# A change to a kernel

A Trainium2 kernel in raw Bass. Each change is traced through the code before it is run; then its result is given, and at the end why.

## The inputs

The reference program's inputs, by name, type and shape:

~~~text
x: float32 [4, 512, 256]
ctx_1024: float32 [4, 64, 256]
L0_attn_lambdas: float32 [6, 1, 1, 256]
L0_attn_k_A: float32 [256, 64]
L0_attn_k_B: float32 [64, 256]
L0_attn_g_A: float32 [256, 128]
L0_attn_g_B: float32 [128, 256]
L0_attn_w_A: float32 [256, 64]
L0_attn_w_B: float32 [64, 256]
L0_attn_w_miu: float32 [1, 1, 256]
L0_attn_a_A: float32 [256, 64]
L0_attn_a_B: float32 [64, 256]
L0_attn_a_time: float32 [1, 1, 256]
L0_attn_x_A: float32 [256, 192]
L0_attn_x_B: float32 [6, 32, 256]
L0_attn_x_miu: float32 [1, 1, 256]
L0_attn_x_time: float32 [4, 64]
L0_attn_gn_gamma: float32 [256]
L0_attn_gn_beta: float32 [256]
L0_attn_rW: float32 [256, 256]
L0_attn_kW: float32 [256, 256]
L0_attn_vW: float32 [256, 256]
L0_attn_oW: float32 [256, 256]
L0_xattn_Wq: float32 [16, 256, 16]
L0_xattn_bq: float32 [16, 16]
L0_xattn_Wk: float32 [16, 256, 16]
L0_xattn_bk: float32 [16, 16]
L0_xattn_Wv: float32 [16, 256, 16]
L0_xattn_bv: float32 [16, 16]
L0_xattn_Wo: float32 [256, 256]
L0_xattn_bo: float32 [256]
L0_ffn_Wg: float32 [256, 8]
L0_ffn_bg: float32 [8]
L0_ffn_W1: float32 [8, 256, 1024]
L0_ffn_W2: float32 [8, 256, 1024]
L0_ffn_W3: float32 [8, 1024, 256]
L1_attn_in_proj_w: float32 [4, 256, 1024]
L1_attn_conv_w: float32 [4, 512, 4]
L1_attn_conv_b: float32 [4, 512]
L1_attn_x_proj_w: float32 [4, 512, 48]
L1_attn_dt_proj_w: float32 [4, 16, 512]
L1_attn_dt_proj_b: float32 [4, 512]
L1_attn_A_log: float32 [4, 512, 16]
L1_attn_D: float32 [4, 512]
L1_attn_out_proj_w: float32 [4, 512, 256]
L1_attn_ln_w: float32 [4, 256]
L1_attn_ln_b: float32 [4, 256]
L1_xattn_fm_w: float32 [16, 16]
L1_xattn_fm_b: float32 [16]
L1_xattn_fc_w: float32 [256, 512]
L1_xattn_fc_b: float32 [256]
L1_ffn_ln1_g: float32 [256]
L1_ffn_ln1_b: float32 [256]
L1_ffn_w1: float32 [1024, 256]
L1_ffn_b1: float32 [1024]
L1_ffn_ln2_g: float32 [1024]
L1_ffn_ln2_b: float32 [1024]
L1_ffn_w2: float32 [256, 1024]
L1_ffn_b2: float32 [256]
~~~

## The kernel

This version passes the check below. Parts that the changes do not touch are left out, as marked.

~~~python
from contextlib import ExitStack
import numpy as np
import concourse.bass as bass
from concourse import mybir
F32 = mybir.dt.float32
BF16 = mybir.dt.bfloat16
U32 = mybir.dt.uint32
I32 = mybir.dt.int32
ALU = mybir.AluOpType
ACT = mybir.ActivationFunctionType
AX = mybir.AxisListType
ds, ts = bass.ds, bass.ts
P = 128
B, T, D = 4, 512, 256
TOK = B * T
NT = TOK // P
TPB = T // P
DC = D // P
LN_EPS = 1e-5
class Steps:
    def __init__(self, sem, names, before=0):
        self.sem, self.names, self.next, self.before = sem, names.split(), 0, before
# ... lines 23 to 27 left out
    def at(self, name, turn=0):
        return self.sem, (turn + self.before) * len(self.names) + self.names.index(name) + 2
    def done(self, turn=0):
# ... lines 31 to 34 left out
    def sb(name, shape, dt=F32):
        return ctx.enter_context(nc.sbuf_tensor(name, shape, dt))
    def pb(name, shape, dt=F32):
        return ctx.enter_context(nc.psum_tensor(name, shape, dt))
    def sem(name):
        return ctx.enter_context(nc.semaphore(name))
# ... lines 41 to 44 left out
def begin(eng, *steps):
    for s in steps:
        eng.sem_inc(s.sem, 1 + s.before * len(s.names))
def full(t):
    return t[tuple(slice(None) for _ in t.shape)]
# ... lines 50 to 52 left out
    sb, pb, sem = memory(nc, ctx)
    m = Shared()
    m.x = sb("x", [P, NT, D])
    m.ident = sb("ident", [P, P])
# ... lines 57 to 72 left out
    sb, pb, sem = memory(nc, ctx)
# ... lines 74 to 82 left out
    at = np.arange(width)
# ... lines 84 to 133 left out
LN_VECTOR, LN_SCALAR = "lnstats lnmean lneps lnrstd lnout", "lnsqrt"
class ln_buffers:
    def __init__(self, sb, name, n):
        self.n = n
        self.stats, self.mv = sb(f"{name}_stats", [P, n, 6]), sb(f"{name}_mv", [P, n, 2])
        self.sd, self.rstd = sb(f"{name}_sd", [P, n]), sb(f"{name}_rstd", [P, n])
def ln_vector(nc, v, m, dve, act, turn, ln, src, dst, eps=LN_EPS, pre="ln"):
    ln_statistics(nc, v, m, dve, turn, ln, src, eps, pre)
    ln_normalise(nc, v, dve, act, turn, ln, src, dst, pre)
def ln_statistics(nc, v, m, dve, turn, ln, src, eps=LN_EPS, pre="ln"):
# ... lines 144 to 153 left out
def ln_normalise(nc, v, dve, act, turn, ln, src, dst, pre="ln"):
# ... lines 155 to 160 left out
def ln_scalar(nc, a, dve, act, turn, ln, pre="ln"):
    a.wait_ge(*dve.at(pre + "eps", turn))
    nc.scalar.activation(ln.sd[:, :], ln.sd[:, :], ACT.Sqrt).then_inc(*act(pre + "sqrt"))
# ... lines 164 to 176 left out
def rwkv_features(nc, g, m):
    with ExitStack() as ctx:
        sb, pb, sem = memory(nc, ctx)
# ... lines 180 to 189 left out
        xs = sb("rf_xs", [P, TPB, D])
        xT = sb("rf_xT", [P, DC, T + 1])
# ... lines 192 to 203 left out
        bank = [pb(f"rf_p{i}", [P, 512]) for i in range(8)]
        weights_in, x_staged = sem("rf_weights_in"), sem("rf_x_staged")
        zeroed = sem("rf_zeroed")
        signal = lambda name, steps: Steps(sem(f"rf_{name}"), steps, 2)
# ... lines 208 to 274 left out
                    nc.vector.scalar_tensor_tensor(wide(yw), wide(yw), 0.0, wide(e1), ALU.max, ALU.add).then_inc(*dve_t("sp"))
# ... lines 276 to 487 left out
def rwkv_scan(nc, g, m):
# ... lines 489 to 492 left out
    with ExitStack() as ctx:
        sb, pb, sem = memory(nc, ctx)
# ... lines 495 to 508 left out
        S = sb("rs_S", [P, NCH + 1, DC, N1])
# ... lines 510 to 515 left out
        bank = [pb(f"rs_p{i}", [P, 512]) for i in range(8)]
# ... lines 517 to 520 left out
        signal = lambda name, steps: Steps(sem(f"rs_{name}"), steps, 1)
        each = lambda name: " ".join(f"{name}{h}" for h in heads) + " "
# ... lines 523 to 527 left out
        dvf, acf = signal("vector_f", "cum dif left right base end"), signal("scalar_f", "ep em")
        pes, dvs, acs = signal("tensor_s", "s0 s1 s2 s3 y"), signal("vector_s", "s0 s1 s2 s3 carry"), signal("scalar_s", "y")
# ... lines 530 to 541 left out
        with nc.Block() as block:
# ... lines 543 to 705 left out
            def _(t):
# ... lines 707 to 735 left out
                def body(it, state=True):
# ... lines 737 to 775 left out
                    for q in range(NCH):
                        s = slice(CH * q, CH * q + CH)
                        for h in heads:
                            hp, po = half[h]
                            hc = slice(h * N1, (h + 1) * N1)
# ... lines 781 to 801 left out
        sb, pb, sem = memory(nc, ctx)
# ... lines 803 to 805 left out
        gn, ln = ln_buffers(sb, "ro_gn", NG), ln_buffers(sb, "ro_ln", TPB)
# ... lines 807 to 809 left out
        bank = [pb(f"ro_p{i}", [P, 512]) for i in range(4)]
        weights_in = sem("ro_weights_in")
        signal = lambda name, steps: Steps(sem(f"ro_{name}"), steps, 1)
# ... lines 813 to 896 left out
HC = H2 // DC
def cross_attention(nc, g, m):
    UN = TPB * DC
    NPAIR = HC // 2
    NE = 4
    LAG = 3
    with ExitStack() as ctx:
        sb, pb, sem = memory(nc, ctx)
# ... lines 905 to 912 left out
        xs = sb("ca_xs", [P, TPB, D])
        xT, qT = sb("ca_xT", [P, DC, T]), sb("ca_qT", [P, DC, T])
# ... lines 915 to 918 left out
        mx, sm = sb("ca_mx", [P, NE, HC]), sb("ca_sm", [P, NE, HC])
        E, A = sb("ca_E", [P, NE, HC, SK]), sb("ca_A", [P, NE, HC, SK])
        aT = sb("ca_aT", [P, DC, NPAIR, T])
        oT = sb("ca_oT", [P, DC, T])
        ln = ln_buffers(sb, "ca_ln", TPB)
        bank = [pb(f"ca_p{i}", [P, 512]) for i in range(8)]
        context_in, weights_in = sem("ca_context_in"), sem("ca_weights_in")
        us = range(UN)
        signal = lambda name, steps: Steps(sem(f"ca_{name}"), steps, 1)
# ... lines 928 to 952 left out
                    nc.gpsimd.tensor_copy(xs[:, :, :], m.x[:, ds(TPB * b, TPB), :]).then_inc(*pool_h("xs"))
# ... lines 954 to 984 left out
                    def at(u):
                        a.wait_ge(*pe_u.at(f"at{u}", b))
                        tl, c = u // DC, u % DC
                        nc.scalar.activation(aT[:, c, :, tl * P:(tl + 1) * P], bank[6 + u % 2][:, :].rearrange("p (j n) -> p j n", j=NPAIR), ACT.Copy).then_inc(*act_u(f"at{u}"))
# ... lines 989 to 1089 left out
                    def at(u):
                        t.wait_ge(*pool_u.at(f"nm{u}", b))
                        if u == 0:
                            t.wait_ge(*dve_t.at("res", b - 1))
                        if u >= 2:
                            t.wait_ge(*act_u.at(f"at{u - 2}", b))
                        for j in range(NPAIR):
                            i = nc.tensor.transpose(bank[6 + u % 2][:, j * P:(j + 1) * P], A[:, u % NE, 2 * j:2 * j + 2, :].rearrange("p h s -> p (h s)"), m.ident[:, :])
                        i.then_inc(*pe_u(f"at{u}"))
# ... lines 1099 to 1137 left out
def expert_memory(nc, ctx, m):
    sb, pb, sem = memory(nc, ctx)
    m.rows_in = nc.dram_tensor("expert_rows", [SLOTS, D], F32, kind="Internal").ap()
    m.rows_out = nc.dram_tensor("expert_results", [SLOTS + 1, D], F32, kind="Internal").ap()
# ... lines 1142 to 1145 left out
    m.w_in = [sem(f"me_w_in{e}") for e in range(NE5)]
# ... lines 1147 to 1149 left out
def moe_route(nc, g, m):
    with ExitStack() as ctx:
        sb, pb, sem = memory(nc, ctx)
# ... lines 1153 to 1155 left out
        first = sb("mr_first", [P, E8, NT])
        expert = sb("mr_expert", [P, NT, E8])
        xs, xT = sb("mr_xs", [P, TPB, D]), sb("mr_xT", [P, DC, T])
# ... lines 1159 to 1163 left out
        before, seq = sb("mr_before", [P, E8, NT]), sb("mr_seq", [P, NT, E8])
        tot = sb("mr_tot", [P, E8, NT])
        pick = sb("mr_pick", [P, 2, NT, E8])
        pos, over, slot = sb("mr_pos", [P, 2, NT]), sb("mr_over", [P, 2, NT]), sb("mr_slot", [P, 2, NT])
        bank = [pb(f"mr_p{i}", [P, 512]) for i in range(4)]
# ... lines 1169 to 1174 left out
        act2 = Steps(sem("mr_scalar2"), "exp")
        dve2 = Steps(sem("mr_vector2"), "top topi topf hot label tot scan before seq pick pos over cap slot1 slot2 slot "
                     "idx diff one w1 w2")
        with nc.Block() as block:
# ... lines 1179 to 1194 left out
                    nc.gpsimd.tensor_copy(xs[:, :, :], m.x[:, ds(TPB * b, TPB), :]).then_inc(*pool("xs"))
# ... lines 1196 to 1225 left out
            def _(v):
# ... lines 1227 to 1229 left out
                tt, tsc = nc.vector.tensor_tensor, nc.vector.tensor_scalar
# ... lines 1231 to 1268 left out
                nc.vector.tensor_reduce(full(pos), full(pick), AX.X, ALU.add).then_inc(*dve2("pos"))
# ... lines 1270 to 1288 left out
def moe_experts(nc, g, m):
    NE, FC = NE5, FC5
    disp, outs, W12, W3, w_in = m.rows_in, m.rows_out, m.W12, m.W3, m.w_in
    TURNS = E8 // NE
    with ExitStack() as ctx:
        sb, pb, sem = memory(nc, ctx)
# ... lines 1295 to 1300 left out
        ln = ln_buffers(sb, "me_ln", TPB)
        bank = [pb(f"me_p{i}", [P, 512]) for i in range(8)]
# ... lines 1303 to 1309 left out
        dve2 = Steps(sem("me_vector2"), "y1 y2 " + LN_VECTOR)
        act2 = Steps(sem("me_scalar2"), LN_SCALAR)
        idx = lambda k, i: bass.IndirectOffsetOnAxis(ap=m.slot[:, k, i:i + 1], axis=0)
        with nc.Block() as block:
# ... lines 1314 to 1340 left out
            def _(a):
# ... lines 1342 to 1344 left out
                with a.Fori(0, TURNS) as i:
                    for e in es:
# ... lines 1347 to 1362 left out
                        nc.scalar.activation(oe[e][0:CT[2][1], 2, :], bank[7][0:CT[2][1], 0:D], ACT.Copy).then_inc(*act(f"o{e}"))
# ... lines 1364 to 1370 left out
            def _(v):
                begin(v, dve, dve2)
                with v.Fori(0, TURNS) as i:
# ... lines 1374 to 1379 left out
                v.wait_ge(*dve.turns(TURNS))
                stt = nc.vector.scalar_tensor_tensor
                for b in range(B):
# ... lines 1383 to 1390 left out
                    ln_vector(nc, v, m, dve2, act2, b, ln, x, x)
            @block.tensor
            def _(t):
                begin(t, pe)
                with t.Fori(0, TURNS) as i:
                    for e in es:
# ... lines 1397 to 1402 left out
                        for c in range(DC):
                            for q, (s0, n) in enumerate(CT):
                                s = nc.tensor.transpose(bank[c][:, s0:s0 + n], xe[e][0:n, q, c * P:(c + 1) * P], m.ident[0:n, 0:n])
                        s.then_inc(*pe(f"xT{e}"))
                        t.wait_ge(w_in[e], 48 * i + 48)
# ... lines 1408 to 1422 left out
        sb, pb, sem = memory(nc, ctx)
# ... lines 1424 to 1429 left out
NL6, DI, DSTATE, DCONV, DTR = 4, 512, 16, 4, 16
MC = DI // P
SPLIT = 8
SU, CU = DSTATE // SPLIT, 2
NBUF, NBC = 4, 3
def mamba(nc, g, m):
    TURNS = NL6 * B
    UN = SPLIT * MC // CU
    us = range(UN)
    assert MC == B
    with ExitStack() as ctx:
        sb, pb, sem = memory(nc, ctx)
        scratch = nc.dram_tensor("mamba_BC", [TURNS, 2 * DSTATE, T], F32, kind="Internal").ap()
        stash = nc.dram_tensor("mamba_x", [P, NT, D], F32, kind="Internal").ap()
        in_w, out_w = sb("mb_in_w", [P, DC, 2 * DI]), sb("mb_out_w", [P, MC, D])
        xp_w, dt_w = sb("mb_xp_w", [P, MC, DTR + 2 * DSTATE]), sb("mb_dt_w", [DTR, DI])
        convd, diagD = sb("mb_convd", [P, MC * DCONV, P]), sb("mb_diagD", [P, MC, P])
        colv = sb("mb_columns", [P, NL6 * MC, 2])
# ... lines 1448 to 1454 stand in the diff
        yg0, yg1 = sb("mb_yg0", [P, 2, CU, T]), sb("mb_yg1", [P, CU, T])
        poly, lnv = sb("mb_poly", [P, MC, T]), sb("mb_lnv", [P, MC, T])
        z = upad[:, :, DCONV - 1:]
        pr = sb("mb_pr", [DTR + 2 * DSTATE, T])
# ... lines 1459 to 1473 stand in the diff
        per = lambda *names: " ".join(f"{n}{k}{c}" for k in us for c in "ab" for n in names)
# ... lines 1475 to 1486 stand in the diff
        def sz(turn, c):
            return sz1[:, turn % 2, c - CU, :] if c >= CU else sz0[:, c, :]
        def yg(turn, c):
            return yg1[:, c - CU, :] if c >= CU else yg0[:, turn % 2, c, :]
        def buffer(k, it):
            return BC[(UN * it + k) % NBC]
        def layer(turn):
            return turn // B
        def tiles(turn, i=0, n=TPB):
            at = TPB * (turn % B) + i
            return m.x[:, at:at + n, :]
        def row(turn, i):
            return m.x[:, TPB * (turn % B) + i, :]
        def colj(j, c, k):
            return colv[:, MC * layer(j) + c, k:k + 1]
        with nc.Block() as block:
            @block.sync
            def _(sp):
                def input_weights(l):
                    sp.dma_start(full(in_w), g["L1_attn_in_proj_w"][l].rearrange("(c p) n -> p c n", p=P)).then_inc(iw_in, 16)
                    sp.dma_start(full(convd), g["mamba_taps"][l]).then_inc(cw_in, 16)
                def skips(l):
                    sp.dma_start(full(diagD), g["mamba_skips"][l]).then_inc(dd_in, 16)
                def feature_weights(l):
                    sp.dma_start(full(xp_w), g["L1_attn_x_proj_w"][l].rearrange("(c p) n -> p c n", p=P)).then_inc(w_in, 16)
                    sp.dma_start(full(dt_w), g["L1_attn_dt_proj_w"][l]).then_inc(w_in, 16)
                def tail_weights(l):
                    sp.dma_start(full(out_w), g["L1_attn_out_proj_w"][l].rearrange("(c p) n -> p c n", p=P)).then_inc(ow_in, 16)
                def affine_weights(l):
                    sp.dma_start(full(lnw), g["L1_attn_ln_w"][l:l + 1, :].rearrange("o n -> (o n)").partition_broadcast(P)).then_inc(lw_in, 16)
                    sp.dma_start(full(lnb), g["L1_attn_ln_b"][l:l + 1, :].rearrange("o n -> (o n)").partition_broadcast(P)).then_inc(lw_in, 16)
                def load_bc(k, it):
                    e = k % HALF
                    src = scratch[it:it + 1, :, :].rearrange("o (x n) t -> (o x) n t", x=2)[:, SU * e:SU * (e + 1), :].partition_broadcast(P)
                    sp.dma_start(full(buffer(k, it)), src).then_inc(bc_in[(UN * it + k) % NBC], 16)
                def store_bc(j):
                    sp.wait_ge(*acf.at("pr", j))
                    sp.dma_start(scratch[j:j + 1, :, :].rearrange("o n t -> (o n) t"), pr[DTR:, :]).then_inc(bc_out, 16)
                for dst, src in ((full(A), g["L1_attn_A_log"].rearrange("l (c p) n -> p (l c) n", p=P)),
                                 (full(colv), g["mamba_columns"])):
                    sp.dma_start(dst, src).then_inc(all_in, 16)
# ... lines 1528 to 1530 left out
                sp.dma_start(stash, full(m.x)).then_inc(stashed, 16)
                store_bc(0)
                sp.wait_ge(bc_out, 16)
                for k in range(NBC):
                    load_bc(k, 0)
                for it in range(TURNS):
                    j, l = it + 1, layer(it)
                    more, ending = j < TURNS, l + 1 < NL6
                    for k in range(NBC, UN):
                        kb, tb = before(k, it, NBC)
                        sp.wait_ge(*pos.at(f"hc{kb}b", tb))
# ... lines 1542 to 1545 left out
                        if k == 8 and it % B == 1:
                            sp.wait_ge(*pot.at("lb", B * l - 1))
# ... lines 1548 to 1550 left out
                        if k == 11 and it % B == 2 and ending:
                            sp.wait_ge(*ppf.at("d3", j))
                            feature_weights(l + 1)
                        if k == 13 and it % B == 2 and ending:
                            sp.wait_ge(*ppf.at("z3", j))
                            input_weights(l + 1)
                        if k == 13 and it % B == 3 and ending:
                            sp.wait_ge(*pps.at("D1", it))
                            skips(l + 1)
                    if more:
                        sp.wait_ge(bc_out, 16 * j + 16)
                        for k in range(NBC):
# ... lines 1563 to 1572 stand in the diff
            @block.gpsimd
            def _(po):
                tt = nc.gpsimd.tensor_tensor
                begin(po, pof, pos, pot)
                nc.gpsimd.memset(upad[:, :, 0:DCONV - 1], 0.0)
                for i in range(2):
                    s = nc.gpsimd.memset(dA[i][:, :, :, 0:1], 0.0)
                s.then_inc(prepared, 1)
                def large_part(j):
# ... lines 1582 to 1588 stand in the diff
                    po.wait_ge(*pof.at("pl", j))
                    tt(delta[:, j % 2, :, :], full(lnv), full(poly), ALU.add).then_inc(*pof("dl"))
                def rate_input(j):
                    po.wait_ge(*pof.at("dl", j))
                    tt(full(poly), delta[:, j % 2, :, :], u[:, j % 2, :, :], ALU.mult).then_inc(*pof("du"))
                def affine(turn):
                    spread = lambda r: r[:, :].rearrange("p (o n) -> p o n", o=1).broadcast_to([P, TPB, D])
                    po.wait_ge(*dvt.at("lnrstd", turn))
                    for i in range(TPB):
                        s = nc.gpsimd.tensor_scalar(row(turn, i), row(turn, i), ln.mv[:, i, 0:1], ln.rstd[:, i:i + 1], ALU.subtract, ALU.mult)
                    s.then_inc(*pot("ln"))
                    po.wait_ge(lw_in, 32 * layer(turn) + 32)
                    po.wait_ge(*pot.at("ln", turn))
# ... lines 1602 to 1611 stand in the diff
                        for c, part in enumerate("ab"):
                            po.wait_ge(*dvs.at(f"sc{k}{part}", it))
                            hk = h[k % NBUF][:, c, :, :]
                            tt(hk, hk, buffer(k, it)[:, 1, :, :], ALU.mult).then_inc(*pos(f"hc{k}{part}"))
                        if it + 1 < TURNS and k == 10:
                            large_part(it + 1)
                        if it + 1 < TURNS and k == 11:
                            small_part(it + 1)
                        if it + 1 < TURNS and k == 12:
                            rate_sum(it + 1)
                        if it + 1 < TURNS and k == 13:
                            rate_input(it + 1)
# ... lines 1624 to 1638 stand in the diff
                        i = av(xT[:, c, :], bank[c][:, :], ACT.Copy)
                    i.then_inc(*acf("xT"))
                def copy_u(j, c):
                    if c == 0:
                        a.wait_ge(*pof.at("pl", j - 1))
                    a.wait_ge(*ppf.at(f"u{c}", j))
                    av(upad[:, c, DCONV - 1:], bank[c % 2][:, :], ACT.Copy).then_inc(*acf(f"u{c}"))
                def silu_u(j, c):
                    if c == 0:
                        a.wait_ge(*pps.at("D1", j - 2))
                        a.wait_ge(*pof.at("du", j - 2))
                    a.wait_ge(*ppf.at(f"v{c}", j))
                    av(u[:, j % 2, c, :], bank[c % 2][:, :], ACT.Silu, bias=colj(j, c, CB)).then_inc(*acf(f"v{c}"))
                def silu_z(j, c):
                    a.wait_ge(*(dvg.at("gate1", j - 2) if c >= CU else dvg.at("gate0", j - 1)))
                    a.wait_ge(*ppf.at(f"z{c}", j))
                    av(sz(j, c), bank[c % 2][:, :], ACT.Silu).then_inc(*acf(f"z{c}"))
                def copy_pr(j):
                    a.wait_ge(*ppf.at("pr", j))
                    a.wait_ge(bc_out, 16 * j)
                    av(pr[:, :], bank[0][0:DTR + 2 * DSTATE, :], ACT.Copy).then_inc(*acf("pr"))
                def softplus1(j, cs):
                    if cs[0] == 0:
                        a.wait_ge(*acs.at(f"dA{UN - 1}b", j - 2))
                        a.wait_ge(*pof.at("du", j - 2))
                    for c in cs:
                        a.wait_ge(*ppf.at(f"d{c}", j))
                        av(z[:, c, :], bank[1 - c % 2][:, :], ACT.Abs, bias=colj(j, c, DTB))
                        av(delta[:, j % 2, c, :], bank[1 - c % 2][:, :], ACT.Relu, bias=colj(j, c, DTB)).then_inc(*acf(f"d{c}"))
                def softplus2(j):
                    a.wait_ge(*acf.at("d3", j))
                    av(z, z, ACT.Exp, scale=-1.0).then_inc(*acf("ze"))
                    a.wait_ge(*acf.at("ze", j))
                    a.wait_ge(*pof.at("dl", j - 1))
                    av(full(lnv), z, ACT.Ln, bias=1.0).then_inc(*acf("ln"))
                    a.wait_ge(*acf.at("ln", j))
                    av(full(lnv), full(lnv), ACT.Relu, bias=shift[:, 0:1]).then_inc(*acf("mx"))
# ... lines 1676 to 1684 stand in the diff
                    for c, part in enumerate("ab"):
                        a.wait_ge(*dvs.at(f"bx{kb}{part}", tb))
                        av(du[c][:, :], poly[:, half * CU + c, :], ACT.Copy).then_inc(*acd(f"du{half}{part}"))
# ... lines 1688 to 1710 stand in the diff
                    for k in us:
                        e, half = k % HALF, k // HALF
                        if k == 0:
                            a.wait_ge(*pof.at("dl", it))
                        kb, tb = before(k, it, 2)
                        for c, part in enumerate("ab"):
                            a.wait_ge(*dvs.at(f"sc{kb}{part}", tb))
                            for s in range(SU):
                                mc, n = half * CU + c, e * SU + s
                                i = av(dA[k % 2][:, c, s, 1:], delta[:, it % 2, mc, 1:], ACT.Exp, scale=A[:, MC * layer(it) + mc, n:n + 1])
                            i.then_inc(*acs(f"dA{k}{part}"))
# ... lines 1722 to 1732 left out
                            copy_pr(j)
                        if more and k == 8:
                            softplus1(j, (0, 1))
                        if more and k == 9:
                            softplus1(j, (2, 3))
                            softplus2(j)
                        if more and k in (11, 12):
                            silu_z(j, 2 * k - 22)
# ... lines 1741 to 1752 stand in the diff
                flat = lambda t: t.rearrange("p s t -> p (s t)")
                begin(v, dvf, dvs, dvg, dvt, dve2)
                v.wait_ge(prepared, 2)
                nc.vector.memset(shift[:, 0:1], -float(np.log1p(SMALL)))
                nc.vector.memset(shift[:, 1:2], -(3.0 ** 0.5) / 4.0)
                nc.vector.memset(shift[:, 2:3], LN_EPS)
                nc.vector.memset(shift[:, 3:4], 13.0 / 16.0)
                tsc(full(A), full(A), -1.0, None, ALU.mult).then_inc(prepared, 1)
                v.wait_ge(prepared, 3)
                def clip(j):
                    v.wait_ge(*acf.at("ln", j))
                    tsc(z, z, SMALL, None, ALU.min).then_inc(*dvf("zs"))
                def gate(it, half):
                    v.wait_ge(*pps.at(f"y{HALF * half + HALF - 1}", it))
                    v.wait_ge(*ppt.at("out", it - 2))
                    v.wait_ge(*acf.at("z3", it))
                    for c in range(CU):
                        i = tt(yg(it, half * CU + c), ybank[c][:, :], sz(it, half * CU + c), ALU.mult)
                    i.then_inc(*dvg(f"gate{half}"))
                def residual(turn):
                    v.wait_ge(*ppt.at("out", turn))
                    v.wait_ge(stashed, 16)
                    for half in range(2):
                        xv = tiles(turn, 2 * half, 2)
                        i = tt(xv, bank[half][:, :].rearrange("p (t n) -> p t n", t=2), xv, ALU.add)
                    i.then_inc(*dvt("res"))
                    v.wait_ge(*dvt.at("res", turn))
                    v.wait_ge(*pot.at("ln", turn - 1))
                    for i in range(TPB):
                        s = nc.vector.bn_stats(ln.stats[:, i, :], row(turn, i))
                    s.then_inc(*dvt("lnstats"))
                    v.wait_ge(*dvt.at("lnstats", turn))
                    for i in range(TPB):
                        s = nc.vector.bn_aggr(ln.mv[:, i, :], ln.stats[:, i, :])
                    s.then_inc(*dvt("lnmean"))
# ... lines 1788 to 1794 stand in the diff
                    for k in us:
                        half = k // HALF
                        kb, tb = before(k, it, NBUF)
                        v.wait_ge(*pps.at(f"y{kb}", tb))
                        wait_bc(v, k, it)
                        for c, part in enumerate("ab"):
                            kp, tp = (k, it) if c else before(k, it, 1)
                            if k % HALF == 0:
                                v.wait_ge(*acd.at(f"du{half}{part}", it))
                            v.wait_ge(*dvs.at(f"sc{kp}{'ab'[1 - c]}", tp))
                            tt(full(bx), du[c][:, :].rearrange("p (o t) -> p o t", o=1).broadcast_to([P, SU, T]),
                               buffer(k, it)[:, 0, :, :], ALU.mult).then_inc(*dvs(f"bx{k}{part}"))
                            v.wait_ge(*dvs.at(f"bx{k}{part}", it))
                            v.wait_ge(*acs.at(f"dA{k}{part}", it))
                            nc.vector.tensor_tensor_scan(flat(h[k % NBUF][:, c, :, :]), flat(dA[k % 2][:, c, :, :]), flat(full(bx)), 0.0,
                                                         ALU.mult, ALU.add).then_inc(*dvs(f"sc{k}{part}"))
                        if it and k == 0:
                            gate(it - 1, 1)
                        if k == HALF:
                            gate(it, 0)
                        if more and k == 9:
                            clip(j)
                        if it and k == 13:
# ... lines 1818 to 1848 stand in the diff
                def u_part(j, c):
                    if c == 0:
                        t.wait_ge(iw_in, 16 * layer(j) + 16)
                    t.wait_ge(*acf.at(f"u{c - 2}" if c >= 2 else "xT", j))
                    inner(bank[c % 2], c * P).then_inc(*ppf(f"u{c}"))
                def conv_part(j, c):
                    if c == 0:
                        t.wait_ge(cw_in, 16 * layer(j) + 16)
                    t.wait_ge(*acf.at(f"v{c - 2}" if c >= 2 else "u3", j))
                    product(nc, bank[c % 2][:, :], [(convd[:, c * DCONV + k, :], upad[:, c, k:k + T]) for k in range(DCONV)]).then_inc(*ppf(f"v{c}"))
                def z_part(j, c):
                    t.wait_ge(*acf.at(f"z{c - 2}" if c >= 2 else "d3", j))
                    inner(bank[c % 2], DI + c * P).then_inc(*ppf(f"z{c}"))
                def projection(j):
                    t.wait_ge(*acf.at("v3", j))
                    t.wait_ge(w_in, 32 * layer(j) + 32)
                    product(nc, bank[0][0:DTR + 2 * DSTATE, :], [(xp_w[:, c, :], u[:, j % 2, c, :]) for c in range(MC)]).then_inc(*ppf("pr"))
                def rate(j, cs):
                    for c in cs:
                        t.wait_ge(*acf.at(f"d{c - 2}" if c >= 2 else "pr", j))
                        mm(bank[1 - c % 2][:, :], dt_w[:, c * P:(c + 1) * P], pr[0:DTR, :], start=True, stop=True).then_inc(*ppf(f"d{c}"))
                def out(turn, free):
                    t.wait_ge(*dvg.at("gate1", turn))
                    t.wait_ge(*free)
                    t.wait_ge(ow_in, 16 * layer(turn) + 16)
                    for q in range(TPB):
                        i = product(nc, bank[q // 2][:, (q % 2) * D:(q % 2 + 1) * D],
                                    [(yg(turn, c)[:, q * P:(q + 1) * P], out_w[:, c, :]) for c in range(MC)])
                    i.then_inc(*ppt("out"))
                x_part(0)
                for c in range(MC):
                    u_part(0, c)
                for c in range(MC):
                    conv_part(0, c)
                projection(0)
                rate(0, range(MC))
                for c in range(MC):
                    z_part(0, c)
                x_part(1)
                for it in range(TURNS):
                    j = it + 1
                    more = j < TURNS
                    for k in us:
                        e, half = k % HALF, k // HALF
                        if e == 0:
                            t.wait_ge(*(dvg.at("gate0", it) if half else dvg.at("gate1", it - 1)))
                            t.wait_ge(dd_in, 16 * layer(it) + 16)
                            for c in range(CU):
                                i = mm(ybank[c][:, :], diagD[:, half * CU + c, :], u[:, it % 2, half * CU + c, :], start=True, stop=False)
                            i.then_inc(*pps(f"D{half}"))
                        for c, part in enumerate("ab"):
                            t.wait_ge(*pos.at(f"hc{k}{part}", it))
                            for s in range(SU):
                                i = mm(ybank[c][:, :], m.ident[:, :], h[k % NBUF][:, c, s, :], start=False, stop=e == HALF - 1 and s == SU - 1)
                        i.then_inc(*pps(f"y{k}"))
# ... lines 1904 to 1911 left out
                        if more and k == 5:
                            rate(j, (0, 1))
                        if more and k == 6:
                            rate(j, (2, 3))
# ... lines 1916 to 1918 left out
                        if it and k == 10:
                            out(it - 1, acf.at("z3", j if more else it))
                        if j + 1 < TURNS and k == 13:
                            x_part(j + 1)
                t.wait_ge(*dvt.at("res", TURNS - 2))
                out(TURNS - 1, acf.at("z3", TURNS - 1))
def feature_attention(nc, g, m):
    UN = TPB * DC
    NPAIR = HC // 2
    NE = 4
    LAG = 3
    FO = 2 * D // P
    with ExitStack() as ctx:
        sb, pb, sem = memory(nc, ctx)
# ... lines 1933 to 1939 left out
        xs, xT = sb("fa_xs", [P, TPB, D]), sb("fa_xT", [P, DC, T])
# ... lines 1941 to 1945 left out
        mx, sm = sb("fa_mx", [P, NE, HC]), sb("fa_sm", [P, NE, HC])
        E, A = sb("fa_E", [P, NE, HC, SK]), sb("fa_A", [P, NE, HC, SK])
        aT = sb("fa_aT", [P, DC, NPAIR, T])
        oT = sb("fa_oT", [P, FO, T])
        ln = ln_buffers(sb, "fa_ln", TPB)
        bank = [pb(f"fa_p{i}", [P, 512]) for i in range(8)]
        context_in, weights_in, negated, mapped = sem("fa_context_in"), sem("fa_weights_in"), sem("fa_negated"), sem("fa_mapped")
        us = range(UN)
        signal = lambda name, steps: Steps(sem(f"fa_{name}"), steps, 1)
        lagging = lambda now, late: " ".join(f"{now}{u}" + (f" {late}{u - LAG}" if u >= LAG else "") for u in us) + "".join(f" {late}{u}" for u in us[-LAG:])
        pe_h, pe_u, pe_t = signal("tensor_h", "xT z"), signal("tensor_u", lagging("sc", "at")), signal("tensor_t", "o fc")
        dve_h, dve_t = signal("vector_h", "vz kbd vbd"), signal("vector_t", "res fcb " + LN_VECTOR)
# ... lines 1958 to 1960 left out
        with nc.Block() as block:
# ... lines 1962 to 1972 left out
            def _(po):
                begin(po, pool_h, pool_u)
                po.wait_ge(context_in, 32)
                def stage(b):
                    hold(po, m, pe_h.at("xT", b - 1))
                    nc.gpsimd.tensor_copy(cx[:, :], ctx2[:, ds(b, 1), :].rearrange("p o n -> p (o n)"))
                    nc.gpsimd.tensor_copy(xs[:, :, :], m.x[:, ds(TPB * b, TPB), :]).then_inc(*pool_h("xs"))
                def body(b, following=True):
                    for u in us:
# ... lines 1982 to 1984 left out
                        nc.gpsimd.tensor_tensor(A[:, u % NE, :, :], E[:, u % NE, :, :],
                                                sm[:, u % NE, :].rearrange("p (h o) -> p h o", o=1).broadcast_to([P, HC, SK]), ALU.mult).then_inc(*pool_u(f"nm{u}"))
# ... lines 1987 to 2015 left out
                    def at(u):
                        a.wait_ge(*pe_u.at(f"at{u}", b))
                        tl, c = u // DC, u % DC
                        nc.scalar.activation(aT[:, c, :, tl * P:(tl + 1) * P], bank[6 + u % 2][:, :].rearrange("p (j n) -> p j n", j=NPAIR), ACT.Copy).then_inc(*act_u(f"at{u}"))
# ... lines 2020 to 2128 left out
                    def at(u):
                        t.wait_ge(*pool_u.at(f"nm{u}", b))
                        if u == 0:
                            t.wait_ge(*dve_t.at("res", b - 1))
                        if u >= 2:
                            t.wait_ge(*act_u.at(f"at{u - 2}", b))
                        for j in range(NPAIR):
                            i = nc.tensor.transpose(bank[6 + u % 2][:, j * P:(j + 1) * P], flat(A[:, u % NE, 2 * j:2 * j + 2, :]), m.ident[:, :])
                        i.then_inc(*pe_u(f"at{u}"))
# ... lines 2138 to 2172 left out
def quantised_ffn(nc, g, m):
    HF = 1024
    FC = HF // P
    with ExitStack() as ctx:
        sb, pb, sem = memory(nc, ctx)
# ... lines 2178 to 2191 left out
        stats, mv, sd, rstd = (sb(f"qf_{n}", s) for n, s in (("stats", [P, TPB, 2, 6]), ("mv", [P, TPB, 2]), ("sd", [P, TPB]), ("rstd", [P, TPB])))
        bank = [pb(f"qf_p{i}", [P, 512]) for i in range(4)]
# ... lines 2194 to 2199 left out
        each = lambda name: " ".join(f"{name}{q}" for q in tl)
        signal = lambda name, steps: Steps(sem(f"qf_{name}"), steps, 2)
# ... lines 2202 to 2204 left out
        act1, act2 = signal("scalar_1", "ansqrt q h1T " + each("g")), signal("scalar_2", "bnsqrt " + each("q") + " " + each("h2T") + " cnsqrt")
        dve1 = signal("vector_1", pre("an", LN_VECTOR) + " g1 b1n " + quant("a") + " " + each("e"))
        dve_st = signal("vector_stats", "bnstats bnmean bneps")
        dve2 = signal("vector_2", "bnrstd " + each("bnout") + " " + each("g2_") + " " + quant("b") + " res b2 " + pre("cn", LN_VECTOR))
        pool2 = signal("pool_2", each("b2n"))
        row = lambda n, w: rows[n][:, :].rearrange("p (o n) -> p o n", o=1).broadcast_to([P, TPB, w])
        with nc.Block() as block:
# ... lines 2212 to 2278 left out
            def _(v):
                begin(v, dve1, dve2, dve_st, ws)
                tt, stt, tsc = nc.vector.tensor_tensor, nc.vector.scalar_tensor_tensor, nc.vector.tensor_scalar
# ... lines 2282 to 2355 left out
                nc.vector.tensor_copy(identb[:, :], m.ident[:, :]).then_inc(*ws("ident"))
# ... lines 2357 to 2474 left out
~~~

## The check

Each version is built for the chip and then run in the instruction-level simulator with its race detector on. The run must end, and the outputs must be finite and agree with the reference within bounds. A version can fail by a data race, a semaphore race, a deadlock, NaN or inf, wrong values, a read of memory that it has not written, or a refusal by the build. The simulator fills memory that was never written with NaN and refuses most reads of bytes that still belong to an earlier tile.

## Change 1, to the kernel above

~~~diff
--- before.py
+++ after.py
@@ -1448,7 +1448,7 @@
         A = sb("mb_A", [P, NL6 * MC, DSTATE])
         shift = sb("mb_shift", [P, 4])
         lnw, lnb = sb("mb_lnw", [P, D]), sb("mb_lnb", [P, D])
-        xs, xT = sb("mb_xs", [P, TPB, D]), sb("mb_xT", [P, DC, T])
+        xT = sb("mb_xT", [P, DC, T])
         upad = sb("mb_upad", [P, MC, T + DCONV - 1])
         u, delta = sb("mb_u", [P, 2, MC, T]), sb("mb_delta", [P, 2, MC, T])
         sz0, sz1 = sb("mb_sz0", [P, CU, T]), sb("mb_sz1", [P, 2, CU, T])
@@ -1459,15 +1459,16 @@
         BC = [sb(f"mb_BC{i}", [P, 2, SU, T]) for i in range(NBC)]
         dA = [sb(f"mb_dA{i}", [P, CU, SU, T]) for i in range(2)]
         h = [sb(f"mb_h{i}", [P, CU, SU, T]) for i in range(NBUF)]
-        ln, fln = ln_buffers(sb, "mb_ln", TPB), ln_buffers(sb, "mb_fln", NT)
+        ln = ln_buffers(sb, "mb_ln", TPB)
+        fln = [ln_buffers(sb, f"mb_fln{i}", 2 * TPB) for i in range(2)]
         ybank = [pb(f"mb_y{i}", [P, 512]) for i in range(CU)]
         du = [pb(f"mb_du{i}", [P, 512]) for i in range(CU)]
         bx = pb("mb_bx", [P, SU, T])
         bank = [pb(f"mb_p{i}", [P, 512]) for i in range(2)]
         CB, DTB = 0, 1
         HALF = UN // 2
-        all_in, iw_in, cw_in, w_in, ow_in, dd_in, stashed, lw_in, back, bc_out, prepared, staged = (
-            sem(f"mb_{n}") for n in ("all_in", "iw_in", "cw_in", "w_in", "ow_in", "dd_in", "stashed", "lw_in", "back", "bc_out", "prepared", "staged"))
+        all_in, iw_in, cw_in, w_in, ow_in, dd_in, stashed, lw_in, back, bc_out, prepared = (
+            sem(f"mb_{n}") for n in ("all_in", "iw_in", "cw_in", "w_in", "ow_in", "dd_in", "stashed", "lw_in", "back", "bc_out", "prepared"))
         bc_in = [sem(f"mb_bc_in{i}") for i in range(NBC)]
         cs, ms = range(CU), range(MC)
         each = lambda *names: " ".join(f"{n}{c}" for c in ms for n in names)
@@ -1475,12 +1476,12 @@
         signal = lambda name, steps, before=2: Steps(sem(f"mb_{name}"), steps, before)
         ppf, ppt = signal("tensor_f", f"xT {each('u')} {each('v')} pr {each('d')} {each('z')}"), signal("tensor_t", "out")
         pps = signal("tensor_s", "D0 " + " ".join(f"y{k}" for k in us[:HALF]) + " D1 " + " ".join(f"y{k}" for k in us[HALF:]))
-        acf = signal("scalar_f", f"xT {each('u')} {each('v')} pr {each('d')} ze ln mx {each('z')} sh sq xs")
+        acf = signal("scalar_f", f"xT {each('u')} {each('v')} pr {each('d')} ze ln mx {each('z')}")
         acs, act_ = signal("scalar_s", per("dA")), signal("scalar_t", "lnsqrt")
         dvf, dvs = signal("vector_f", "zs"), signal("vector_s", per("bx", "sc"))
-        acd, dvg = signal("scalar_d", "du0a du0b du1a du1b"), signal("vector_g", "gate0 gate1")
+        acq, acd, dvg = signal("scalar_q", "sh sq"), signal("scalar_d", "du0a du0b du1a du1b"), signal("vector_g", "gate0 gate1")
         dvt = signal("vector_t", "res lnstats lnmean lnrstd")
-        pof, pos, pot = signal("pool_f", "ll pl dl du"), signal("pool_s", per("hc")), signal("pool_t", "ln lw lb", B)
+        pof, pos, pot = signal("rate", "ll pl dl du"), signal("pool_s", per("hc")), signal("affine", "ln lw lb", B)
         dve2, act2 = Steps(sem("mb_vector2"), "res " + LN_VECTOR), Steps(sem("mb_scalar2"), LN_SCALAR)
         def before(k, it, n):
             return (k - n, it) if k >= n else (k - n + UN, it - 1)
@@ -1563,10 +1564,10 @@
                             kb, tb = before(k, j, NBC)
                             sp.wait_ge(*pos.at(f"hc{kb}b", tb))
                             load_bc(k, j)
-                sp.wait_ge(*acs.at(f"dA{UN - 1}b", TURNS - 1))
+                sp.wait_ge(*pps.at("D1", TURNS - 1))
                 sp.wait_ge(*pof.at("du", TURNS - 1))
                 sp.wait_ge(stashed, 16)
-                sp.dma_start(delta[:, :, :, :].rearrange("p a c t -> p (a c t)"), stash.rearrange("p t d -> p (t d)")).then_inc(back, 16)
+                sp.dma_start(u[:, :, :, :].rearrange("p a c t -> p (a c t)"), stash.rearrange("p t d -> p (t d)")).then_inc(back, 16)
             def wait_bc(eng, k, it):
                 n = UN * it + k
                 eng.wait_ge(bc_in[n % NBC], 16 * (n // NBC) + 16)
@@ -1582,7 +1583,7 @@
                     po.wait_ge(*acf.at("mx", j))
                     tt(full(lnv), full(lnv), delta[:, j % 2, :, :], ALU.add).then_inc(*pof("ll"))
                 def small_part(j):
-                    po.wait_ge(*acf.at("sq", j))
+                    po.wait_ge(*acq.at("sq", j))
                     tt(full(poly), full(poly), z, ALU.mult).then_inc(*pof("pl"))
                 def rate_sum(j):
                     po.wait_ge(*pof.at("ll", j))
@@ -1602,10 +1603,6 @@
                     tt(tiles(turn), tiles(turn), spread(lnw), ALU.mult).then_inc(*pot("lw"))
                     po.wait_ge(*pot.at("lw", turn))
                     tt(tiles(turn), tiles(turn), spread(lnb), ALU.add).then_inc(*pot("lb"))
-                large_part(0)
-                small_part(0)
-                rate_sum(0)
-                rate_input(0)
                 for it in range(TURNS):
                     for k in us:
                         wait_bc(po, k, it)
@@ -1624,15 +1621,10 @@
                         if it > 1 and k == 3:
                             affine(it - 2)
                 affine(TURNS - 2)
-                affine(TURNS - 1)
             @block.scalar
             def _(a):
                 av = nc.scalar.activation
-                begin(a, acf, acs, acd, act_, act2)
-                def stage_x(j):
-                    a.wait_ge(*pot.at("lb", j - B))
-                    a.wait_ge(*ppf.at("xT", j - 1))
-                    av(full(xs), tiles(j), ACT.Copy).then_inc(*acf("xs"))
+                begin(a, acf, acs, acq, acd, act_, act2)
                 def copy_x(j):
                     a.wait_ge(*ppf.at("xT", j))
                     for c in range(DC):
@@ -1676,9 +1668,9 @@
                 def softplus3(j):
                     a.wait_ge(*dvf.at("zs", j))
                     a.wait_ge(*acd.at("du1b", j - 1))
-                    av(full(poly), z, ACT.Square, scale=3.0 ** -0.5, bias=shift[:, 1:2]).then_inc(*acf("sh"))
-                    a.wait_ge(*acf.at("sh", j))
-                    av(full(poly), full(poly), ACT.Identity, bias=shift[:, 3:4]).then_inc(*acf("sq"))
+                    av(full(poly), z, ACT.Square, scale=3.0 ** -0.5, bias=shift[:, 1:2]).then_inc(*acq("sh"))
+                    a.wait_ge(*acq.at("sh", j))
+                    av(full(poly), full(poly), ACT.Identity, bias=shift[:, 3:4]).then_inc(*acq("sq"))
                 def inputs(it, half):
                     kb, tb = before(half * HALF, it, 1)
                     a.wait_ge(*pof.at("du", it))
@@ -1688,23 +1680,20 @@
                 def root(turn):
                     a.wait_ge(*dvt.at("lnmean", turn))
                     av(ln.sd[:, :], ln.mv[:, :, 1], ACT.Sqrt, bias=shift[:, 2:3]).then_inc(*act_("lnsqrt"))
-                a.wait_ge(all_in, 32)
-                av(full(A), full(A), ACT.Exp).then_inc(prepared, 1)
-                a.wait_ge(prepared, 3)
-                a.wait_ge(*ppf.at("xT", -1))
-                av(full(xs), tiles(0), ACT.Copy).then_inc(staged, 1)
                 copy_x(0)
                 for c in ms:
                     copy_u(0, c)
+                a.wait_ge(all_in, 32)
+                av(full(A), full(A), ACT.Exp).then_inc(prepared, 1)
                 for c in ms:
                     silu_u(0, c)
                 copy_pr(0)
+                a.wait_ge(prepared, 3)
                 softplus1(0, ms)
                 softplus2(0)
+                softplus3(0)
                 for c in ms:
                     silu_z(0, c)
-                softplus3(0)
-                stage_x(1)
                 for it in range(TURNS):
                     j = it + 1
                     more = j < TURNS
@@ -1741,12 +1730,11 @@
                             silu_z(j, 2 * k - 21)
                         if more and k == 12:
                             softplus3(j)
-                            if j + 1 < TURNS:
-                                stage_x(j + 1)
                         if it and k == 15:
                             root(it - 1)
+                ln_scalar(nc, a, dve2, act2, 0, fln[0])
                 root(TURNS - 1)
-                ln_scalar(nc, a, dve2, act2, 0, fln)
+                ln_scalar(nc, a, dve2, act2, 1, fln[1])
             @block.vector
             def _(v):
                 tt, stt, tsc = nc.vector.tensor_tensor, nc.vector.scalar_tensor_tensor, nc.vector.tensor_scalar
@@ -1788,7 +1776,40 @@
                 def inverse(turn):
                     v.wait_ge(*act_.at("lnsqrt", turn))
                     nc.vector.reciprocal(ln.rstd[:, :], ln.sd[:, :]).then_inc(*dvt("lnrstd"))
+                def first_rate():
+                    v.wait_ge(*acf.at("mx", 0))
+                    tt(full(lnv), full(lnv), delta[:, 0, :, :], ALU.add).then_inc(*pof("ll"))
+                    v.wait_ge(*acq.at("sq", 0))
+                    tt(full(poly), full(poly), z, ALU.mult).then_inc(*pof("pl"))
+                    v.wait_ge(*pof.at("ll", 0))
+                    v.wait_ge(*pof.at("pl", 0))
+                    tt(delta[:, 0, :, :], full(lnv), full(poly), ALU.add).then_inc(*pof("dl"))
+                    v.wait_ge(*pof.at("dl", 0))
+                    tt(full(poly), delta[:, 0, :, :], u[:, 0, :, :], ALU.mult).then_inc(*pof("du"))
+                def last_affine():
+                    turn = TURNS - 1
+                    spread = lambda r: r[:, :].rearrange("p (o n) -> p o n", o=1).broadcast_to([P, TPB, D])
+                    v.wait_ge(*dvt.at("lnrstd", turn))
+                    for i in range(TPB):
+                        s = tsc(row(turn, i), row(turn, i), ln.mv[:, i, 0:1], ln.rstd[:, i:i + 1], ALU.subtract, ALU.mult)
+                    s.then_inc(*pot("ln"))
+                    v.wait_ge(lw_in, 32 * layer(turn) + 32)
+                    v.wait_ge(*pot.at("ln", turn))
+                    tt(tiles(turn), tiles(turn), spread(lnw), ALU.mult).then_inc(*pot("lw"))
+                    v.wait_ge(*pot.at("lw", turn))
+                    tt(tiles(turn), tiles(turn), spread(lnb), ALU.add).then_inc(*pot("lb"))
+                def add_input(i):
+                    first = 2 * TPB * i
+                    v.wait_ge(*pot.at("lb", TURNS - 4 + 2 * i + 1))
+                    v.wait_ge(back, 16)
+                    tt(m.x[:, first:first + 2 * TPB, :].rearrange("p t d -> p (t d)"), m.x[:, first:first + 2 * TPB, :].rearrange("p t d -> p (t d)"),
+                       u[:, i, :, :].rearrange("p c t -> p (c t)"), ALU.add).then_inc(*dve2("res"))
+                def last_norm(i):
+                    v.wait_ge(*dve2.at("res", i))
+                    x = lambda n: m.x[:, 2 * TPB * i + n, :]
+                    ln_vector(nc, v, m, dve2, act2, i, fln[i], x, x)
                 clip(0)
+                first_rate()
                 for it in range(TURNS):
                     j = it + 1
                     more = j < TURNS
@@ -1818,31 +1839,29 @@
                             residual(it - 1)
                         if it and k == 15:
                             inverse(it - 1)
+                add_input(0)
                 gate(TURNS - 1, 1)
+                last_norm(0)
                 residual(TURNS - 1)
                 inverse(TURNS - 1)
-                v.wait_ge(*pot.at("lb", TURNS - 1))
-                v.wait_ge(back, 16)
-                tt(m.x[:, :, :].rearrange("p t d -> p (t d)"), m.x[:, :, :].rearrange("p t d -> p (t d)"),
-                   delta[:, :, :, :].rearrange("p a c t -> p (a c t)"), ALU.add).then_inc(*dve2("res"))
-                x = lambda i: m.x[:, i, :]
-                ln_vector(nc, v, m, dve2, act2, 0, fln, x, x)
+                last_affine()
+                add_input(1)
+                last_norm(1)
             @block.tensor
             def _(t):
                 mm = nc.tensor.matmul
                 begin(t, ppf, pps, ppt)
                 def x_part(j):
                     if j == 0:
-                        t.wait_ge(staged, 1)
                         t.wait_ge(m.consts_in, m.n_consts)
                     else:
-                        t.wait_ge(*acf.at("xs", j - 1))
+                        t.wait_ge(*pot.at("lb", j - B))
                         t.wait_ge(*acf.at("z3", j - 1))
                     if j > 2:
                         t.wait_ge(*dvt.at("res", j - 3))
                     for c in range(DC):
                         for q in range(TPB):
-                            i = nc.tensor.transpose(bank[c][:, q * P:(q + 1) * P], xs[:, q, c * P:(c + 1) * P], m.ident[:, :])
+                            i = nc.tensor.transpose(bank[c][:, q * P:(q + 1) * P], m.x[:, TPB * (j % B) + q, c * P:(c + 1) * P], m.ident[:, :])
                     i.then_inc(*ppf("xT"))
                 def inner(bk, f0):
                     return product(nc, bk[:, :], [(in_w[:, k, f0:f0 + P], xT[:, k, :]) for k in range(DC)])
~~~

### Trace

**1. The hunks in order.**
- Buffers: `xs` goes (TPB·D·4 = 4096 B per partition). `xT` stays.
- `fln` becomes two buffer sets of 8 rows instead of one of 16. The semaphore `staged` goes.
- Signals: `sh sq` move from `acf` to a new `acq`, and `xs` leaves `acf`. `pof` and `pot` only change name.
- Sync: the final reload goes into `u` instead of `delta`, after `D1` of turn 15.
- Pool: `small_part` waits on `acq`. The turn-0 rate steps and `affine(15)` leave the pool.
- Scalar: `stage_x` is gone. `copy_x(0)` and `copy_u(0)` now come before the `all_in` wait, and `a.wait_ge(prepared, 3)` comes after `copy_pr(0)`. `softplus3(0)` precedes the `silu_z(0)` calls. There are two `ln_scalar` calls.
- Vector: `first_rate`, `last_affine`, `add_input`, `last_norm` are added.
- Tensor: `x_part` transposes `m.x` directly and waits on `pot` "lb" j-4.

**2. Space and shapes.** SBUF shrinks by 4096 B, and the `fln` total is unchanged. `u` holds 2·4·512 = 4096 elements per partition, which equals NT·D = 16·256. `u[:, i]` is 2048 = 8·256 elements. The shapes match.

**3. Reload into `u`.** The last readers of `u` are the D0/D1 matmuls of turn 15, the pool's `du` multiply and the earlier projection. The sync engine waits on `pps` D1 at 15 and `pof` "du" at 15. Tensor matmuls complete in program order, so D1 covers D0 and the projection. This closes.

**4. `m.x` read by the transposes.** For j = 5 the call stands at it = 3, k = 13, and waits on `pot` "lb" at 1, which `affine(1)` gives at it = 3, k = 3. The next writer, `residual(5)`, waits on `out` at 5, later on the tensor queue. For j = 1 the wait is "lb" at -3: (−3+4)·3+2+2 = 7, below the starting 1+4·3 = 13. This closes. PSUM reuse is held by `z3` of j-1 and `res` of j-3, as before.

**5. `first_rate` on `pof`.** `pof` starts at 1+2·4 = 9, put there by the pool's `begin`; "ll" at 0 is 10. Can the vector increment before the pool's `begin`? The vector waits `prepared` ≥ 2 first. That needs one increment from the scalar's Exp and one from the pool's memset, which follows `begin`. Can the pool's turn-1 "ll" overtake? The pool is at k = 10 by then, past waits on `sc0a`. That scan needs `bx0a`, which needs the `du0a` copy, which comes after `inputs` waits on `pof` "du" at 0. This closes.

**6. `prepared` and the zeroed columns.** The pool writes `nc.gpsimd.memset(upad[:, :, 0:DCONV - 1], 0.0)`, columns 0..2 of every chunk, and signals through `s.then_inc(prepared, 1)` on the later dA memset. The reader is `conv_part(0, c)`: `(convd[...], upad[:, c, k:k + T])` for k in 0..3. For k = 0, 1, 2 this reads columns 0..2. Which wait orders it after the memset?

- `conv_part(0, 0)` waits on `cw_in` at 16 and on `acf` "u3" at 0; for c = 2, on `v0`.
- Before the change, the scalar passed `a.wait_ge(prepared, 3)` ahead of `copy_x(0)`, so "xT", "u0".."u3" all carried the memset. Tensor also waited on `staged`, from behind the same wait.
- Now the scalar runs `copy_x(0)`, the `copy_u(0)` calls, the `all_in` wait and Exp, then the `silu_u(0)` calls. `prepared` comes only after `copy_pr(0)`.

**7. Any other path from pool to tensor?** `copy_u(0, 0)` waits on `pof` "pl" at -1, which is (−1+2)·4+1+2 = 7. The pool's `begin` brings `pof` to 9 before the memsets, so this proves only that `begin` ran. The -2 wait in `silu_u` (`pof` "du") is met at 5, likewise by `begin`. `x_part(0)` waits on `m.consts_in`, which is not this memset. `u_part(0, 0)` waits on `iw_in`. The weight DMAs of layer 0 stand in left-out lines 1528 to 1530; no printed line ties them to `prepared`. The scalar's copies write `upad[:, c, DCONV - 1:]`, from column 3, so they do not touch the memset's bytes.

The pool write and the tensor read of `upad` columns 0..2 therefore have no ordering chain. Per the Trainium skill's architecture page, engines run in parallel and synchronise only through semaphores. The memset is small and would usually land first, so values may be right, but the race detector checks for order.

**8. The other reads moved ahead of `prepared`.** `silu_u(0)` uses `colv` as bias, loaded under `all_in`, which is waited before it. `shift` is read first in `softplus2(0)`, after `prepared` ≥ 3. `A` is read in the loop, later. These close. No deadlock appears: the vector needs only Exp and the pool memset for `prepared` ≥ 2.

**9. `acq` and `softplus3(0)`.** `acq` is begun on the scalar; "sh" and "sq" alternate there. `softplus3(0)` waits on `zs`, from `clip(0)`, which waits on "ln" at 0, issued before it. `poly` is free at the start. This closes.

**10. `pot` at the end.** The pool runs `affine(14)` after its loop: ln14 = (14+4)·3+0+2 = 56, lw14 = 57, lb14 = 58. The vector runs `last_affine`, whose ln15 is 59. What holds the vector's first increment behind lb14? `residual(15)` waits only on `pot.at("ln", turn - 1)`, value 56. `out(15)` waits on `gate1`, `z3`, `ow_in` and `res` 14. `root(15)` waits on `lnmean`. None names lw14 or lb14. So the vector's ln15 increment can raise `pot` to 57 while the pool's `lw` multiply is in flight, and `po.wait_ge(*pot.at("lw", turn))` could be met by it. That is a semaphore race at the end of the section, a second fault.

**11. Final norms.** `add_input(0)` waits on "lb" at 13, covering batches 0 and 1. `add_input(1)` waits on lb15 = 61, reached only when all increments have landed. `dve2` is called as res + five ln steps, twice; `act2` has turns 0 and 1 in matching order on the scalar. This closes.

**12. Weighing.** Two faults remain. The `upad` access is met first, in turn 0, and lacks an ordering chain on every schedule; the only reservation is the left-out weight-load lines. The `pot` race comes at turn 15. The forecast is a data race between the pool's memset of `upad[:, :, 0:3]` and the first convolution matmuls, with the semaphore race on `pot` as the next candidate.

Verdict before the run: it fails with a data race (chance of passing: 4 in 100).

### Result

The version failed with a data race.

~~~text
RaceCondition: Single-core race (core 0)
READ(mb_upad) without proper synchronization with prior op WRITE(mb_upad) which is Pool instruction #285, but this READ is only synchronized with Pool instructions through #284.
Prior Instruction I-6080 :  PL Memset out=[dt.float32@mb_upad_set:[[2060, 128], [515, 4], [1, 3]]] mode=Const constant=0 
Current Instruction I-14151 :  PE Matmult wait:S[mb_scalar_f]>=48 out=[dt.float32@mb_p0_set:[[512, 128], [1, 512]]] in=[dt.float32@mb_upad_set:[[2060, 128], [1, 512]], dt.float32@mb_convd_set:[[2048, 128], [1, 128]]] start_tensor_calc=True stop_tensor_calc=False tile_size=(128, 128) tile_position=(0, 0) 
~~~

## Trying a fix

Steps 6 and 7 found this fault: Pool instruction #285 is the `upad` memset, while the PE matmul waiting for `mb_scalar_f` >= 48 knows Pool only through #284. Tensor needs `prepared` itself before `conv_part(0, c)`. Step 10's `pot` fault needs "lb" of turn 14 before `last_affine`.

~~~diff
--- before.py
+++ after.py
@@ -1789,4 +1789,5 @@
                 def last_affine():
                     turn = TURNS - 1
+                    v.wait_ge(*pot.at("lb", turn - 1))
                     spread = lambda r: r[:, :].rearrange("p (o n) -> p o n", o=1).broadcast_to([P, TPB, D])
                     v.wait_ge(*dvt.at("lnrstd", turn))
@@ -1898,4 +1899,5 @@
                 for c in range(MC):
                     u_part(0, c)
+                t.wait_ge(prepared, 3)
                 for c in range(MC):
                     conv_part(0, c)
~~~

All three `prepared` increments can arrive without `conv_part`: the scalar's Exp needs only the `u_part(0, c)` results already queued, and the pool and vector need nothing later. The convolution then follows the memset. The vector's ln15 now follows lb14 = 58, which the pool reaches without the vector's final steps. No count or space changes. The remaining risk is an ordering once carried by the early scalar wait or by `stage_x`, perhaps in left-out lines. Chance of passing: 87 in 100.

The patched version passed the check.

The pass confirms that both waits together satisfy the check; neither was run alone, and the patched version was not run on a chip. The memset race is cured with more order than needed: `prepared` 3 also holds the convolution behind the `dA` memsets, the Exp and the scaling of `A`, an overlap given up. An increment of a separate semaphore on the `upad` memset, with a tensor wait for it before `conv_part(0, 0)`, would suffice. The try's "needs only the `u_part(0, c)` results" is false: Exp also waits for `all_in` 32.

## Why change 1 failed

The deciding rule, from the Trainium skill's architecture overview, is that engines are ordered only through semaphores.

Before the change, the scalar's early wait on `prepared` 3 protected the padding: "u3" carried the memset to the convolution, and `staged` carried it to the tensor engine as well.

A chip has no such order either: a late memset would let the convolution read whatever those columns held before (not run).

The trace in hindsight. The forecast was right. Steps 6 and 7 decided it, by following the memset to the matmul and finding that the remaining waits prove only `begin`. Step 7 left open lines 1528 to 1530, the first weight loads; the message settles that no path through them covers the memset. Step 10's second fault recounts correctly: ln14 = 56, lw14 = 57, lb14 = 58, ln15 = 59, so a vector increment at 56 could meet the Pool's wait for 57. The patched version does not have it, because `v.wait_ge(*pot.at("lb", turn - 1))` holds the vector at 58. No run shows that race by itself.

To carry over. When a start-up wait is removed or moved later, list every one-time write which that wait covered, including for other engines through the chain, and find a remaining semaphore path to each first reader. When a shared step counter passes to another engine, check for each wait on it that every increment the wait does not count is ordered after the wait or after the increments it counts. Making the new owner wait for the previous owner's last increment, as here, is one simple way.
